# A change to a kernel

A Trainium2 kernel in raw Bass. Each change is traced through the code before it is run; then its result is given, and at the end why.

## The inputs

From the reference program:

~~~python
kernel_name = 'mk_decoder_preln_d2_seqx_r8_a91ad9'
~~~

The reference program's inputs, by name, type and shape:

~~~text
x: float32 [4, 256, 256]
itok_BxS_13_99985: int32 [4, 256]
ctx_2048: float32 [4, 256, 256]
L0_attn_Wq: float32 [256, 256]
L0_attn_bq: float32 [256]
L0_attn_Wk: float32 [64, 256]
L0_attn_bk: float32 [64]
L0_attn_Wv: float32 [64, 256]
L0_attn_bv: float32 [64]
L0_attn_Wo: float32 [256, 256]
L0_attn_bo: float32 [256]
L0_ffn_gate_w: float32 [8, 256]
L0_ffn_w1: float32 [8, 256, 352]
L0_ffn_w2: float32 [8, 176, 256]
L0_ffn_sw1: float32 [176, 256]
L0_ffn_sw2: float32 [176, 256]
L0_ffn_sw3: float32 [256, 176]
L1_attn_in_proj_w: float32 [2112, 256]
L1_attn_conv1d_weight: float32 [1536, 1, 4]
L1_attn_conv1d_bias: float32 [1536]
L1_attn_z_bias: float32 [512]
L1_attn_D: float32 [64]
L1_attn_out_proj_w: float32 [256, 512]
L1_ffn_gate_weight: float32 [8, 256]
L1_ffn_gate_up_weights: float32 [8, 352, 256]
L1_ffn_down_weights: float32 [8, 256, 176]
L1_ffn_shared_gate_up: float32 [704, 256]
L1_ffn_shared_down: float32 [256, 352]
~~~

## The kernel

This version passes the check below. Parts that the changes do not touch are left out, as marked.

~~~python
from contextlib import ExitStack
import numpy as np
import concourse.bass as bass
from concourse import mybir
ALU = mybir.AluOpType
ACT = mybir.ActivationFunctionType
AX = mybir.AxisListType
F32 = mybir.dt.float32
F32R = mybir.dt.float32r
BF16 = mybir.dt.bfloat16
I32 = mybir.dt.int32
U32 = mybir.dt.uint32
P = 128
B, L, D = 4, 256, 256
TOK = B * L
NT = L // P
KD = D // P
EPS = 1e-5
NH, HD = 16, 16
NKV = 4
QSCALE = HD ** -0.5
NEG = -1e30
SLOTS = 6
KQ = SLOTS * HD
VW = 32
VOCAB, E0 = 12500, 4
DVE_EXPERTS = 3
PER_EXPERT = VOCAB // E0
NE, FE = 8, 176
HALF = TOK // 2
TH = HALF // P
GU = 2 * FE
FH = FE // 2
WU = KD * GU + 2 * D
NBK = (2 * HALF + NE * (P - 1)) // P
SHARED = {"C": 1, "F": 2}
FIRST_EXPERT = {"C": 0, "F": 2}
FIRST_SHARED = {"C": NE, "F": 0}
UNITS = {s: NE + n for s, n in SHARED.items()}
SPLITS = {"C": (8, 4, 5, 6, 7, 0, 1, 2, 3), "F": (2, 3, 4, 5, 6, 7, 8, 9, 0, 1)}
SPLIT_EARLY = {"C": 5, "F": 8}
EARLY = KD * (384 + D) + E0 * KD * D + E0 * TOK // 2
AUX = 384 + D + NT * 320
WMOE = 3840
DI, NS, NG, NV = 512, 64, 8, 64
PV = DI // NV
CONV = DI + 2 * NG * NS
CT = CONV // P
KS = 4
NB = 12
HG = 4
NHG = NV // HG
PAIRS = CT // 2
BESIDE_C = 8
FIRST_PAIRS = 8
FIRST_SPLITS = (8, 11)
LATER_SPLITS = (4, 8)
REST = 1
SECOND_SPLITS = (6, 10)
LAG = 5
MUL_LAG = 2
UNIT_SLOTS = ((0, "cb", 0), (3, "state", 0), (3, "at", 1), (6, "y_t", -1), (7, "dz", 1), (8, "dz2", 1), (9, "dy_t", -1),
# ... lines 63 to 66 left out
COMB_SLOTS = (2, 3, 5, 6)
LATER_TURNS = (6, 9)
SECOND_STEPS = ((21, "dt_in"), (22, "dtc"), (23, "dt_p1"), (24, "dt_a1"), (25, "dt_p2"), (26, "dt_a2"), (27, "dt_p3"), (28, "dt_a3"),
                (29, "dt_sum"), (33, "acum"), (34, "acumc"), (37, "last"), (38, "lastc"), (39, "dec_in"), (40, "dec_exp"),
                (41, "ap_hi"), (42, "ap_mid"), (43, "ap_lo"), (44, "ddt"))
BESIDE_C_STEPS = ((4, "dt_in"), (4, "dtc"), (4, "dt_p1"), (5, "dt_a1"), (5, "dt_p2"), (5, "dt_a2"), (6, "dt_p3"), (6, "dt_a3"),
                  (6, "dt_sum"), (7, "acum"), (7, "acumc"), (8, "last"), (8, "lastc"), (8, "dec_in"), (9, "dec_exp"),
                  (9, "ap_hi"), (9, "ap_mid"), (10, "ap_lo"), (10, "ddt"))
PAIR_SLOTS = (((1, "din"), (2, "din2"), (3, "ev"), (5, 1), (6, 2), (8, 3), (9, "th"), (10, "silu")),
              ((4, "din"), (5, "din2"), (6, "ev"), (9, 1), (10, 2), (11, 3), (12, "th"), (13, "silu")),
              ((10, "din"), (11, "din2"), (12, "ev"), (13, 1), (14, 2), (15, 3), (16, "th"), (18, "silu")))
RR = 3 + 3 * HG
GH = NHG // 2
RA = HG * 3 * GH
LOADS_IN_E = {(0, 2): (0,), (0, 6): (1, 2), (0, 10): (3,), (1, 2): (4,), (1, 6): (5, 6), (1, 10): (7,), (2, 2): (8,), (2, 6): (9,)}
SPLITS_IN_E = {(0, 8): (0,), (1, 0): (1,), (1, 4): (2,), (1, 8): (3,), (2, 0): (4,), (2, 4): (5,), (2, 8): (6,), (3, 1): (7,)}
def blocks(s):
    routed = [[("r", hf, j) for j in range(NBK)] for hf in range(2)]
    shared = [[("sh", t, n) for t in range(4 * hf, 4 * hf + 4) for n in range(SHARED[s])] for hf in range(2)]
    order = shared[0] + routed[0] + routed[1] + shared[1] if s == "C" else routed[0] + routed[1] + shared[0] + shared[1]
    return [(s, *b) for b in order]
def schedule(stages):
    steps = []
    after = {s: stages[i + 1] if i + 1 < len(stages) else None for i, s in enumerate(stages)}
    def norm(s, b):
        if after[s] is not None:
            steps.append(("ln", after[s], b))
    def turn(s, b):
        if s is not None and s != "E":
            steps.append(("lt", s, b))
    for b in range(B):
        steps.append(("ln", stages[0], b))
        turn(stages[0], b)
    late, last_norm = [], []
    beside_c = BESIDE_C if "D" in stages and stages[stages.index("D") - 1:stages.index("D")] == "C" else 0
    if stages[0] == "B":
        steps.append(("tokens", "B", 0))
    def din(m):
        steps.extend((kind, "D", divmod(m, PAIRS)) for kind in ("din", "din2", "ev"))
    def taps(m):
        steps.extend(("tap", "D", (*divmod(m, PAIRS), k)) for k in range(1, KS))
    def silu(m):
        steps.append(("th", "D", divmod(m, PAIRS)))
        steps.append(("silu", "D", divmod(m, PAIRS)))
    for s in stages:
        steps.append(("switch", s, 0))
        nxt = after[s]
        if s in "AE":
# ... lines 115 to 132 left out
            for b in range(B):
                for k in range(NB):
# ... lines 135 to 146 left out
                        steps.append(("o_t", s, b - 1))
                    if k == 3 and b:
                        steps.append(("o", s, b - 1))
                        if s == "A" or b < 3:
                            norm(s, b - 1)
                    if k == 2 and b == 0 and nxt == "B":
                        steps.append(("tokens", "B", 0))
                    if k == 6:
                        steps.append(("y_t", s, (b, 0)))
                    if k == 5 and s == "E" and b == 3:
                        norm(s, b - 1)
                    if k == (7 if s == "E" and b < 3 else 9) and b:
                        turn(nxt, b - 1)
                    if s == "E" and nxt == "F":
                        steps.extend(("wload", nxt, i) for i in LOADS_IN_E.get((b, k), ()))
                        steps.extend(("wsplit", nxt, i) for i in SPLITS_IN_E.get((b, k), ()))
                        if (b, k) == (2, 8):
                            steps.append(("gate", nxt, 0))
                        if (b, k) == (2, 10):
                            steps.extend((("rank", nxt, 0), ("route", nxt, 0), ("send", nxt, 0)))
                if b + 1 < B:
                    steps.append(("m_t", s, b + 1))
                steps.append(("y_t", s, (b, 1)))
                if b + 2 < B:
                    steps.append(("stack_t", s, b + 2))
            steps.append(("o_t", s, B - 1))
            steps.append(("o", s, B - 1))
            norm(s, B - 1)
            late.append((nxt, B - 1))
        elif s == "B":
            steps.append(("b_mask", s, 0))
            while late:
                turn(*late.pop(0))
            steps.append(("b_mask", s, 1))
            steps.append(("b_h", s, 0))
            steps.append(("b_h", s, 1))
            steps.extend(("wload", nxt, i) for i in range(UNITS["C"]))
            for b in range(B):
                steps.extend(("wsplit", nxt, i) for i in ((0, 1), (2,), (3,), (4,))[b])
                steps.append(("b_y", s, b))
                if b == 2:
                    turn(nxt, 0)
                    turn(nxt, 1)
                    steps.append(("gate", nxt, 0))
                if b == 3:
                    steps.extend((("rank", nxt, 0), ("route", nxt, 0), ("send", nxt, 0)))
                if b < 2:
                    norm(s, b)
            late.extend((nxt, b) for b in (2, 3))
        elif s in "CF":
            bl = blocks(s)
            n = len(bl)
            last_of = {hf: max(q for q, b in enumerate(bl) if b[1] == "r" and b[2] == hf) for hf in range(2)}
            events = {}
            def at_step(q, *what):
                events.setdefault(q, []).extend(what)
            for i in range(SPLIT_EARLY[s], UNITS[s]):
                at_step((i - SPLIT_EARLY[s]) // 2 if s == "C" else 2 + 2 * (i - SPLIT_EARLY[s]), ("wsplit", s, i))
            if s == "C":
                for b in (2, 3):
                    at_step(b + 1, ("ln", s, b))
                    at_step(b + 3, ("lt", s, b))
            else:
                at_step(0, *(("lt", *l) for l in late))
            late = []
            at_step(8 if s == "C" else 2, ("gate", s, 1))
            at_step(11 if s == "C" else 5, ("rank", s, 1), ("route", s, 1), ("send", s, 1))
            for hf in range(2):
                q = last_of[hf] + 4
                held = s == "C" and hf
                if not held:
                    at_step(q, *(("gath", s, (hf, m)) for m in range(8)))
                    for m in range(8):
                        at_step(q + 2 + m // 2, ("comb", s, (hf, m)))
                    if nxt:
                        at_step(q + 3, ("ln", nxt, 2 * hf))
                        at_step(q + 5, ("ln", nxt, 2 * hf + 1))
            if nxt == "D":
                q = last_of[0] + 4
                at_step(4, ("d_init", nxt, 0))
                at_step(q + 5, ("lt", nxt, 0))
                at_step(q + 7, ("lt", nxt, 1))
                for j, kind in BESIDE_C_STEPS:
                    at_step(q + 7 + (j - 4) * 3 // 2, (kind, nxt, 0))
                for m in range(beside_c):
                    j = q + 6 + m if m < 6 else q + 9 + m - 6
                    j = (q + 6, q + 7, q + 8, q + 9, q + 10, q + 11, q + 12, q + 13)[m]
                    at_step(j, *((kind, nxt, divmod(m, PAIRS)) for kind in ("din", "din2", "ev")))
                    at_step(j + 1, *(("tap", nxt, (*divmod(m, PAIRS), k)) for k in range(1, KS)))
                    at_step(j + 2, *((kind, nxt, divmod(m, PAIRS)) for kind in ("th", "silu")))
            steps.extend(("ld", s, q) for q in range(5))
            steps.extend(("bx", s, q) for q in range(2))
# ... lines 239 to 261 left out
            def put(slot, kind, key):
                slots.setdefault(slot, []).append((kind, s, key))
# ... lines 264 to 313 left out
    def fill(ring, *key):
        at[ring][key] = len(at[ring])
# ... lines 316 to 366 left out
def decoder(nc, A, out, stages="ABCDEF"):
    steps = schedule(stages)
    at = number(steps)
    with ExitStack() as ctx:
        def sb(name, shape, dt=F32):
            return ctx.enter_context(nc.sbuf_tensor("s_" + name, shape, dt))
        def ps(name):
            return ctx.enter_context(nc.psum_tensor(name, [P, 512], F32))
        def sem(name):
            return ctx.enter_context(nc.semaphore(name))
        bank = [ps(f"bank{i}") for i in range(8)]
        V = bank[0:2]
        AR = [bank[2], bank[3], bank[6]]
        S = bank[2:4]
        R = bank[6]
        O = bank[4:6]
        T = bank[7]
        G = bank[0:4]
        Y = bank[5:7]
        XB = bank[2]
        HB = bank[3:5]
# ... lines 388 to 400 left out
        ARENA = 26176
        WIN = ARENA + EARLY + AUX + WMOE
        WOUT = WIN + KD * (CONV + DI + NV)
        HI = {"C": ARENA + KD * (384 + D) - 2 * UNITS["C"] * WU, "F": WOUT + DI // P * D - 2 * UNITS["F"] * WU}
        LO = {s_: HI[s_] + UNITS[s_] * WU for s_ in "CF"}
        NR, NYB, NGB = 3, 3, 4
        WORK = {"C": ARENA + EARLY, "F": 0}
        SPLIT_AT = {s_: WORK[s_] + (NGB + NR + NYB) * D for s_ in "CF"}
        def over(name, base, size, dtype=F32R):
            with ExitStack() as lent:
                lent.enter_context(nc.sbuf_tensor("s_below_" + name, [P, base], F32))
                return lent.enter_context(nc.sbuf_tensor("s_" + name, [P, size], dtype))
# ... lines 413 to 456 left out
        def cut(words, dt=F32, parts=P):
            a = arena[0:parts, at_[0]:at_[0] + words]
            at_[0] += words
            assert at_[0] <= ARENA, at_
            return a if dt is F32 else a.bitcast(dt)
        qf = cut(2 * 512).rearrange("p (c n) -> p c n", c=2)
        stk = cut(2 * 32 * KQ // 2, BF16).rearrange("p (c h s d) -> p c h s d", c=2, h=32, s=SLOTS)
        QT = cut(2 * NH * L // 2, BF16).rearrange("p (c h q) -> p c h q", c=2, h=NH)
        KT = cut(2 * NH * L // 2, BF16).rearrange("p (c h q) -> p c h q", c=2, h=NH)
# ... lines 466 to 469 left out
        MT = cut(L // 2, BF16, 2 * NH)
        NPT = 4
        PT = cut(NPT * 512).rearrange("p (c n) -> p c n", c=NPT)
# ... lines 473 to 486 left out
        NRAW = 2
# ... lines 488 to 491 left out
        NU = B * NT
        AT = cut(2 * P // 2, BF16, RA).rearrange("p (i s) -> p i s", i=2)
        nAT = cut(2 * P // 2, BF16, RA).rearrange("p (i s) -> p i s", i=2)
        RS, RZ = NHG * HG * P // 2, NHG * P // 2
        rows_s = cut(RS, BF16, RR).rearrange("p (j g s) -> p j g s", j=HG, g=NHG)
        rows_z = cut(RZ, BF16, RR).rearrange("p (g z) -> p g z", g=NHG)
        XS = NHG * P
# ... lines 499 to 503 left out
        XD = cut(DI)
        Du = cut(2 * DI).rearrange("p (c n) -> p c n", c=2)
        CBs = cut(2 * NG * P).rearrange("p (c g s) -> p c g s", c=2, g=NG)
        NM = 8
        M4 = cut(4 * 512).rearrange("p (c n) -> p c n", c=4)
        M = [M4[:, c, :] if c < 4 else early[:, (c - 4) * 512:(c - 3) * 512] for c in range(NM)]
# ... lines 510 to 513 left out
        HV = NU * NV // 2
# ... lines 515 to 518 left out
        def half_of(i):
            return i // (NU // 2)
        def words(base, n, size):
            return [mega[:, base + size * i:base + size * (i + 1)] for i in range(n)]
        work = {}
        for s_, base in WORK.items():
            g0 = base + NGB * D
            small = ARENA + 1280 if s_ == "C" else base + 5120
            work[s_] = {
                "gathered": words(base, NGB, D), "rows": words(g0, NR, D), "yb": words(g0 + NR * D, NYB, D),
                **{name: [a[:, D * n:D * (n + 1)] for n in range(2)] for name, a in split[s_].items()},
                "sg": words(small, 2, FE), "act": words(small + 2 * FE, 2, FE)}
            assert g0 + 14 * D <= (WIN if s_ == "C" else HI["F"])
        assert 1280 + 4 * FE <= 2048
        def sems(names):
            return [sem(n) for n in names.split()]
        x_in, const_in, attn_in, ctx_in, tok_in, gate_in, mix_in, hot_in = sems(
            "x_in const_in attn_in ctx_in tok_in gate_in mix_in hot_in")
        NWI = 5
        w_in = [sem(f"w_in{i}") for i in range(NWI)]
        wh_ready, wl_pool, wl_dve, ah_ready, al_ready = sems("wh_ready wl_pool wl_dve ah_ready al_ready")
        stored, init, zero_in = sems("stored init zero_in")
        rows_in = [sem(f"rows_in{i}") for i in range(NR)]
        y_out = [sem(f"y_out{i}") for i in range(NYB)]
        g_in = [sem(f"g_in{i}") for i in range(NGB)]
        sent, bx_full, xh_ready, xl_ready, gu_full, sg_ready, act_ready, bat_full, dn_full, yb_ready, x_moved = sems(
            "sent bx_full xh_ready xl_ready gu_full sg_ready act_ready bat_full dn_full yb_ready x_moved")
        hot_ready, pos_ready = sems("hot_ready pos_ready")
        dv, ac, pl = sems("dv ac pl")
# ... lines 548 to 566 left out
        first = {s: i for i, s in enumerate(stages)}
# ... lines 568 to 571 left out
        def ln_index(s, b):
            return first[s] * B + b
        def attn_index(s, b):
            return attns.index(s) * B + b
        def xn_of(s, b):
            if s == "E":
                k = sum(t < s for t in turned) % 2
                return xnT[:, k].rearrange("p k t -> p (k t)").rearrange("p (n d) -> p n d", d=D)[:, NT * b:NT * b + NT, :]
            return xn[:, b % 2]
        def rounded_off(s, b):
            return xn[:, 0].rearrange("p t d -> p (t d)") if (s, b) == ("E", 0) and begun_in_d else r1
        info, routed_n, x_n, y_n = {}, 0, 0, 0
        for s_ in stages:
            if s_ in "CF":
                for q_, blk in enumerate(blocks(s_)):
# ... lines 587 to 589 left out
                    info[s_, q_] = dict(n=len(info), routed=routed, blk=blk, r=routed_n, x=x_n - (not new_x), new_x=new_x,
                                        y=y_n, new_y=new_x, end_y=end_y)
                    routed_n, x_n, y_n = routed_n + routed, x_n + new_x, y_n + end_y
        n_of_x, moves, move_at, last_move = {}, 0, {}, {}
        for key, f in info.items():
            n_of_x[f["x"]] = f["n"]
        for kind, s_, i_ in steps:
            if kind == "yst" and not info[s_, i_]["routed"] and info[s_, i_]["end_y"]:
                moves += 1
                move_at["sh", info[s_, i_]["y"]] = moves
                last_move[s_, info[s_, i_]["blk"][2] // NT] = moves
            if kind == "comb":
                moves += 1
                move_at[s_, i_] = moves
                last_move[s_, 2 * i_[0] + i_[1] // 4] = moves
        by_y = {f["y"]: f for f in info.values() if f["end_y"]}
        routed_in = {s_: sum(f["routed"] for (t_, _), f in info.items() if t_ == s_) for s_ in "CF"}
        gathers = {}
        for kind, s_, i_ in steps:
            if kind == "gath":
                gathers[s_, i_] = len(gathers)
        moves_before = {"C": 0, "F": max([v for k, v in move_at.items() if k[0] == "C"], default=0)}
        splits_before = {"C": 0, "F": UNITS["C"] * ("C" in first)}
        halves_before = {"C": 0, "F": 2 * ("C" in first)}
        early_before = {"C": 0, "F": SPLIT_EARLY["C"] * ("C" in first)}
        blocks_end = {s_: 1 + max([f["n"] for (t_, _), f in info.items() if t_ == s_], default=-1) for s_ in "CF"}
        y_end = {s_: 1 + max([f["y"] for (t_, _), f in info.items() if t_ == s_], default=-1) for s_ in "CF"}
        def xnT_of(s):
            return xnT[:, turned.index(s) % 2]
        def added(s, b):
            if s in "AE":
                return attn_added, attn_index(s, b) + 1
            if s == "B":
                return y_read, at["Y"][s, b] + 1
            if s in "CF":
                return x_moved, last_move[s, b]
            return v_read, at["V"]["dy", s, NT * b + 1] + 1
        def previous(s):
            if s == "D":
                return yb_ready, y_end["C"]
            return added(stages[first[s] - 1], B - 1)
        def before_d(engine):
            if beside_c and first["C"]:
                engine.wait_ge(*previous("C"))
            elif first["D"] and not beside_c:
                engine.wait_ge(*previous("D"))
        out_v = out.rearrange("b (t p) d -> p (b t) d", p=P)
        xd = [nc.dram_tensor(f"xd{hf}", (NBK * P, D), F32).ap() for hf in range(2)]
        yd = [nc.dram_tensor(f"yd{hf}", (NBK * P, D), F32).ap() for hf in range(2)]
        x_v = A["x"].rearrange("b (t p) d -> p (b t) d", p=P)
        ctx_v = A["ctx"].rearrange("b (t p) d -> p (b t) d", p=P)
        def row(name, n):
            return A[name].rearrange("(a n) -> a n", a=1).to_broadcast([P, n])
        block = ctx.enter_context(nc.Block())
        first_moe = next(s_ for s_ in stages if s_ in "CF")
        def y_stored(s, hf, slot):
            last = max(f["y"] for (t_, _), f in info.items() if t_ == s and f["routed"] and f["blk"][2] == hf)
            return sum(1 for y_, f in by_y.items() if y_ <= last and f["routed"] and y_ % NYB == slot)
        def move_of_gather(k):
            return move_at[next(key for key, n_ in gathers.items() if n_ == k)]
        def stage_of(ring, key):
            return key[0] if ring == "Y" else key[1]
        def stack_end(k, t):
            return at["A"]["stack_t", attns[k // B], k % B, t, 2]
        @block.sync
        def _(sp):
# ... lines 656 to 678 left out
            for kind, s, i in steps:
                if kind == "wload":
# ... lines 681 to 685 left out
                    if w >= NWI:
                        sp.wait_ge(wh_ready, w - NWI + 1)
                    sp.dma_start(wraw[s][:, WU * SPLITS[s][i]:WU * (SPLITS[s][i] + 1)], A["w" + s][SPLITS[s][i]]).then_inc(w_in[w % NWI], 16)
                elif kind == "ld":
                    f = info[s, i]
# ... lines 691 to 700 left out
                elif kind == "yst":
# ... lines 702 to 705 left out
                    if s == "F" and j == 0 and hf == 0 and "C" in first:
                        sp.wait_ge(x_moved, moves_before["F"])
                    sp.wait_ge(yb_ready, f["y"] + 1)
                    sp.dma_start(yd[hf][j * P:(j + 1) * P, :], work[s]["yb"][f["y"] % NYB]).then_inc(y_out[f["y"] % NYB], 16)
# ... lines 710 to 741 left out
        def _(pool):
            g = nc.gpsimd
            own = [0]
            def link(ins):
                own[0] += 1
                ins.then_inc(pl, 1)
                pool.wait_ge(pl, own[0])
            link(g.memset(mhalf[:, :], -0.5))
            for kind, s, i in steps:
# ... lines 751 to 754 left out
                elif kind == "switch" and s in "AE":
                    if first[s]:
                        pool.wait_ge(*previous(s))
                    pool.wait_ge(rstd_ready, B * (first[s] + 1) - (s == "E" and "D" in first))
                    if s == "E" and begun_in_d:
                        pool.wait_ge(stack_ready, NT * (attn_index(s, 0) + 1))
# ... lines 761 to 787 left out
                elif kind == "send":
                    if i == 0 and s == first_moe:
                        pool.wait_ge(zero_in, 32)
                    if s == "F" and "C" in first:
                        pool.wait_ge(bx_full, routed_in["C"])
                    pool.wait_ge(pos_ready, halves_before[s] + i + 1)
                    for t in range(TH):
                        b = 2 * i + t // NT
                        if t % NT == 0:
# ... lines 797 to 800 left out
                elif kind == "gath":
                    hf, m = i
                    k = gathers[s, i]
                    if m == 0:
                        for slot in range(NYB):
                            pool.wait_ge(y_out[slot], 16 * y_stored(s, hf, slot))
                    if k >= NGB:
                        pool.wait_ge(x_moved, move_of_gather(k - NGB))
                    g.indirect_dma_start(work[s]["gathered"][k % NGB], None, yd[hf],
                                         bass.IndirectOffsetOnAxis(pos[:, hf, m:m + 1], 0)).then_inc(g_in[k % NGB], 16)
                elif kind == "wsplit":
                    if i >= SPLIT_EARLY[s] and s == "C":
                        continue
                    w = splits_before[s] + i
                    pool.wait_ge(wh_ready, w + 1)
                    u_ = SPLITS[s][i]
                    g.tensor_tensor(w2[s]["l"][:, WU * u_:WU * (u_ + 1)], wraw[s][:, WU * u_:WU * (u_ + 1)], w2[s]["h"][:, WU * u_:WU * (u_ + 1)].bitcast(F32), ALU.subtract
                                    ).then_inc(wl_pool, 1)
                elif kind == "b_mask":
                    pool.wait_ge(mask_ready, E0 - 2)
                    pool.wait_ge(t_read, at["T"]["lt", s, 2 * i + 1] + 1)
                    for e in range(DVE_EXPERTS, E0):
                        g.tensor_tensor(xm[:, i, e], xnT_of(s)[:, :, i * HALF:(i + 1) * HALF],
# ... lines 824 to 877 left out
        def _(act):
            a = nc.scalar
            own = [0]
            def link(ins):
                own[0] += 1
                ins.then_inc(ac, 1)
                act.wait_ge(ac, own[0])
            def start(s):
                if first[s]:
                    act.wait_ge(*previous(s))
            for kind, s, i in steps:
                if kind == "switch":
                    start(s)
                elif kind == "lt":
                    act.wait_ge(t_full, at["T"]["lt", s, i] + 1)
                    a.copy(xnT_of(s)[:, :, i * L:(i + 1) * L], T[:, :].rearrange("p (k q) -> p k q", k=KD)
                           ).then_inc(t_read, 1)
# ... lines 895 to 939 left out
                elif kind == "gate":
                    act.wait_ge(t_full, at["T"]["gate", s, i] + 1)
                    h = 2 * (s == "F" and "C" in first) + i
                    if h:
                        act.wait_ge(pos_ready, h)
                    a.copy(lg[:, :, :], T[:, 0:TH * NE].rearrange("p (t e) -> p t e", t=TH)).then_inc(t_read, 1)
                    act.wait_ge(gsub_ready, h + 1)
                    a.activation(g2[:, :, :], g1[:, :, :], ACT.Exp).then_inc(gexp_ready, 1)
                elif kind == "wsplit":
                    w = splits_before[s] + i
                    u_ = SPLITS[s][i]
                    act.wait_ge(w_in[w % NWI], 16 * (w // NWI + 1))
                    a.copy(w2[s]["h"][:, WU * u_:WU * (u_ + 1)], wraw[s][:, WU * u_:WU * (u_ + 1)]).then_inc(wh_ready, 1)
                elif kind == "gu":
                    n = info[s, i]["n"]
                    act.wait_ge(gu_full, n + 1)
                    if n >= 2:
                        act.wait_ge(act_ready, n - 1)
                    a.activation(work[s]["sg"][n % 2], G[n % 2][:, 0:FE], ACT.Silu).then_inc(sg_ready, 1)
                elif kind == "bat":
                    n = info[s, i]["n"]
# ... lines 961 to 964 left out
                elif kind == "bx":
# ... lines 966 to 973 left out
                    else:
                        t = f["blk"][2]
                        act.wait_ge(t_read, at["T"]["lt", s, t // NT] + 1)
                        src = xnT_of(s)[:, :, t * P:(t + 1) * P]
                    dst = work[s]["xh"][f["x"] % 2]
# ... lines 979 to 982 left out
                elif kind == "dn":
# ... lines 984 to 987 left out
                    if f["y"] >= NYB:
                        p_ = by_y[f["y"] - NYB]
                        if p_["routed"]:
                            act.wait_ge(y_out[f["y"] % NYB], 16 * sum(1 for y_, g_ in by_y.items() if y_ <= p_["y"]
                                                                    and g_["routed"] and y_ % NYB == f["y"] % NYB))
                        else:
                            act.wait_ge(x_moved, move_at["sh", p_["y"]])
                    a.copy(work[s]["yb"][f["y"] % NYB], Y[f["y"] % 2][:, 0:D]).then_inc(yb_ready, 1)
                elif kind == "ev":
# ... lines 997 to 1096 left out
        def _(pe):
            mm = nc.tensor.matmul
            tr = nc.tensor.transpose
            def t_bank(*key):
                if at["T"][key]:
                    pe.wait_ge(t_read, at["T"][key])
                return T
            def v_bank(*key):
                n = at["V"][key]
                if n >= 2:
                    pe.wait_ge(v_read, n - 1)
                return V[n % 2]
            def a_bank(*key):
                n = at["A"][key]
                if n >= 3:
                    pe.wait_ge(a_read, n - 2)
                return AR[n % 3]
            def o_bank(*key):
                n = at["O"][key]
                if n >= 2:
                    pe.wait_ge(o_read, n - 1)
                return O[n % 2]
            def s_bank(*key):
                n = at["S"][key]
                if n >= 2:
                    pe.wait_ge(e_read, n - 1)
                return S[n % 2]
            def r_bank(*key):
                if at["R"][key]:
                    pe.wait_ge(r_read, at["R"][key])
                return R
# ... lines 1128 to 1133 left out
                bk = O[at["O"]["ssd", s, u] % 2]
                quarter, h = divmod(hg, HG)
                for j in range(HG):
                    ins = mm(bk[j * 32:(j + 1) * 32, quarter * P:(quarter + 1) * P],
                             xsp[u % 2][:, quarter, h, j, :, :].rearrange("p q w -> p (q w)"),
                             M[k % NM][:, j * P:(j + 1) * P], start=(h == 0), stop=(h == HG - 1), skip_group_check=True)
                ins.then_inc(m_used, 1)
            offsets = {}
            def splits_needed(s, routed):
                if s == "C":
                    return (SPLIT_EARLY[s], UNITS[s] - SPLIT_EARLY[s]) if routed else (1, 0)
                return early_before[s] + (SPLIT_EARLY[s] if routed else UNITS[s]), 0
            pe.wait_ge(const_in, 64)
            for kind, s, i in steps:
                if kind == "switch":
                    if first[s]:
                        pe.wait_ge(*previous(s))
                        for ring, read in (("V", v_read), ("A", a_read), ("O", o_read), ("G", g_read),
                                           ("Y", y_read), ("S", e_read), ("R", r_read)):
                            done = sum(1 for key in at[ring] if stage_of(ring, key) in first
                                       and first[stage_of(ring, key)] < first[s])
                            if done:
                                pe.wait_ge(read, done)
# ... lines 1157 to 1162 left out
                    if s == "D":
                        pe.wait_ge(mix_in, 96)
                elif kind == "lt":
                    n = ln_index(s, i)
                    bk = t_bank("lt", s, i)
                    pe.wait_ge(xn_ready, n + 1)
                    for k in range(KD):
# ... lines 1170 to 1173 left out
                elif kind == "qkv_mm" and s == "A":
                    i, t = i
                    pe.wait_ge(t_read, at["T"]["lt", s, i] + 1)
                    bk = v_bank("qkv_mm", s, i, t)
                    for k in range(KD):
# ... lines 1179 to 1326 left out
                elif kind == "gate":
                    bk = t_bank("gate", s, i)
                    pe.wait_ge(t_read, at["T"]["lt", s, 2 * i + 1] + 1)
                    for t in range(TH):
                        for k in range(KD):
# ... lines 1332 to 1407 left out
                elif kind == "din":
# ... lines 1409 to 1412 left out
                    else:
                        bk, full = r_bank("din", s, b, j), r_full
                    pe.wait_ge(t_read, at["T"]["lt", s, b] + 1)
                    for k in range(KD):
                        mm(bk[:, 0:L], win[:, k, 2 * j * P:(2 * j + 1) * P],
# ... lines 1418 to 1433 left out
                elif kind == "dt_in":
                    bk = t_bank("dt_in", s, i)
                    pe.wait_ge(mix_in, 96)
                    pe.wait_ge(t_read, at["T"]["lt", s, 2 * i + 1] + 1)
                    for n in range(NU // 2):
                        u = NU // 2 * i + n
# ... lines 1440 to 1526 left out
        def _(dve):
            v = nc.vector
            own = [0]
            def link(ins):
                own[0] += 1
                ins.then_inc(dv, 1)
                dve.wait_ge(dv, own[0])
            dve.wait_ge(x_in, 64)
            for kind, s, i in steps:
                if kind == "ln":
                    n = ln_index(s, i)
                    c = n % 2
                    if first[s]:
                        dve.wait_ge(*added(stages[first[s] - 1], i))
                    for t in range(NT):
                        link(v.bn_stats(stats[:, c, t, :], x[:, NT * i + t, :]))
# ... lines 1543 to 1546 left out
                    if s != "E":
                        others = [None] + [p_ for p_ in stages[:first[s]] if p_ != "E"]
                        before, b_ = (s, i - 2) if i >= 2 else (others[-1], i + 2)
                        if before:
                            dve.wait_ge(t_full, at["T"]["lt", before, b_] + 1)
                            if before in "CF":
                                dve.wait_ge(sent, 128 * (halves_before[before] + b_ // 2 + 1))
# ... lines 1554 to 1557 left out
                elif kind == "qkv_split":
# ... lines 1559 to 1573 left out
                    else:
                        if k % B == 0:
                            dve.wait_ge(ctx_in, 32)
                        if i == 0 and begun_in_d:
                            dve.wait_ge(xs_ready, PAIRS * B)
                            dve.wait_ge(v_read, at["V"]["state", "D", NT * (B - 1) - 1, 1] + 1)
                            dve.wait_ge(t_full, at["T"]["lt", "D", B - 1] + 1)
                        dve.wait_ge(xn_ready, ln_index(s, i) + 1)
                        v.tensor_scalar(qf[:, t, 0:D], xn_of(s, i)[:, t, :], QSCALE, None, ALU.mult)
# ... lines 1583 to 1662 left out
                elif kind == "b_mask":
                    dve.wait_ge(t_read, at["T"]["lt", s, 2 * i + 1] + 1)
                    for e in range(DVE_EXPERTS):
                        v.tensor_tensor(xm[:, i, e], xnT_of(s)[:, :, i * HALF:(i + 1) * HALF],
# ... lines 1667 to 1685 left out
                elif kind == "gate":
                    h = halves_before[s] + i
                    if h == 0:
                        dve.wait_ge(gate_in, 64)
                    dve.wait_ge(t_read, at["T"]["gate", s, i] + 1)
                    wide = [P, TH, NE]
                    link(v.tensor_reduce(gs[:, :], lg[:, :, :], AX.X, ALU.max))
# ... lines 1693 to 1703 left out
                    v.tensor_tensor(hot[:, :, :].rearrange("p (t m) e -> p t m e", m=2), io,
                                    topf[:, :, :].unsqueeze(3).to_broadcast([P, TH, 2, NE]), ALU.is_equal).then_inc(hot_ready, 1)
                    w_ = wts[:, i]
                    if s == "C":
# ... lines 1708 to 1713 left out
                elif kind == "rank":
                    dve.wait_ge(t_full, at["T"]["rank", s, i] + 1)
                    v.tensor_copy(rk[:, :], T[:, 0:(2 * TH + 1) * NE]).then_inc(t_read, 1)
                elif kind == "route":
                    dve.wait_ge(t_read, at["T"]["rank", s, i] + 1)
                    n_e = rk[:, 2 * TH * NE:(2 * TH + 1) * NE]
                    sq = rt4[:, :].rearrange("p (a b) -> p a b", a=NE)
                    four = consts[:, 0:4].unsqueeze(1).to_broadcast([P, NE, 4])
# ... lines 1722 to 1728 left out
                    link(v.tensor_tensor(nb[:, 2, :], nb[:, 0, :], nb[:, 1, :], ALU.add))
                    m3 = rk[:, 0:2 * TH * NE].rearrange("p (m e) -> p m e", e=NE)
                    link(v.scalar_tensor_tensor(m3, nb[:, 1, :].unsqueeze(1).to_broadcast([P, 2 * TH, NE]), float(P), m3,
                                                ALU.mult, ALU.add))
                    link(v.tensor_tensor(m3, m3, hot[:, :, :], ALU.mult))
                    link(v.tensor_reduce(posf[:, :], m3, AX.X, ALU.add))
                    v.tensor_copy(pos[:, i, :], posf[:, :])
                    link(v.tensor_tensor(le[:, :, :], nb[:, 2, :].unsqueeze(1).to_broadcast([P, NBK, NE]),
                                         consts[:, 4 + 2 * NE:4 + 2 * NE + NBK].unsqueeze(2).to_broadcast([P, NBK, NE]), ALU.is_le))
                    link(v.tensor_reduce(ebf[:, :], le[:, :, :], AX.X, ALU.add))
                    link(v.tensor_scalar(ebf[:, :], ebf[:, :], float(NE - 1), float(WU), ALU.min, ALU.mult))
                    v.tensor_scalar(eb[:, i, :], ebf[:, :], float(FIRST_EXPERT[s] * WU), None, ALU.add).then_inc(pos_ready, 1)
                elif kind == "wsplit":
                    if i < SPLIT_EARLY[s] or s == "F":
                        continue
                    w = splits_before[s] + i
                    dve.wait_ge(wh_ready, w + 1)
                    u_ = SPLITS[s][i]
                    v.tensor_tensor(w2[s]["l"][:, WU * u_:WU * (u_ + 1)], wraw[s][:, WU * u_:WU * (u_ + 1)], w2[s]["h"][:, WU * u_:WU * (u_ + 1)].bitcast(F32), ALU.subtract
                                    ).then_inc(wl_dve, 1)
                elif kind == "gu":
                    n = info[s, i]["n"]
                    dve.wait_ge(sg_ready, n + 1)
                    if n >= 2:
                        dve.wait_ge(bat_full, n - 1)
                    v.tensor_tensor(work[s]["act"][n % 2], G[n % 2][:, FE:GU], work[s]["sg"][n % 2], ALU.mult
                                    ).then_inc(act_ready, 1)
                elif kind == "bat":
# ... lines 1757 to 1760 left out
                elif kind == "bx":
                    f = info[s, i]
                    if not f["new_x"]:
                        continue
                    dve.wait_ge(xh_ready, f["x"] + 1)
                    dst, hi = (work[s][name][f["x"] % 2] for name in ("xl", "xh"))
                    if f["routed"]:
                        v.tensor_tensor(dst, XB[:, 0:2 * P], hi.bitcast(F32), ALU.subtract).then_inc(xl_ready, 1)
                    else:
                        t = f["blk"][2]
                        v.tensor_tensor(dst.rearrange("p (k t) -> p k t", k=KD), xnT_of(s)[:, :, t * P:(t + 1) * P],
                                        hi.bitcast(F32).rearrange("p (k t) -> p k t", k=KD), ALU.subtract).then_inc(xl_ready, 1)
                elif kind == "yst":
                    f = info[s, i]
                    if f["routed"] or not f["end_y"]:
                        continue
                    t = f["blk"][2]
                    dve.wait_ge(yb_ready, f["y"] + 1)
                    v.tensor_tensor(x[:, t, :], x[:, t, :], work[s]["yb"][f["y"] % NYB], ALU.add).then_inc(x_moved, 1)
                elif kind == "comb":
                    hf, m = i
                    k = gathers[s, i]
                    t = TH * hf + m // 2
                    dve.wait_ge(g_in[k % NGB], 16 * (k // NGB + 1))
                    if m % 2:
                        dve.wait_ge(x_moved, move_at[s, (hf, m - 1)])
                    elif s == "F" or hf == 1:
                        dve.wait_ge(x_moved, move_at[s, i] - 1)
                    v.scalar_tensor_tensor(x[:, t, :], work[s]["gathered"][k % NGB], wts[:, hf, m // 2, m % 2:m % 2 + 1],
                                           x[:, t, :], ALU.mult, ALU.add).then_inc(x_moved, 1)
                elif kind == "d_init":
                    before_d(dve)
# ... lines 1793 to 1898 left out
                    def quarters(a):
                        return a.rearrange("p (j g f) -> p g j f", j=HG, g=HG)
# ... lines 1901 to 1911 left out
def layouts(inp):
    bf = np.dtype("bfloat16")
    f = {k: np.asarray(v) for k, v in inp.items()}
    def rows(w):
        return np.ascontiguousarray(w.reshape(-1, P, w.shape[1]).transpose(1, 0, 2))
# ... lines 1917 to 1929 left out
    }
    def unit(gate, up, down):
        gu = np.concatenate([gate, up], 1).reshape(KD, P, GU).transpose(1, 0, 2).reshape(P, KD * GU)
        dn = np.pad(down.reshape(2, FH, D), ((0, 0), (0, P - FH), (0, 0))).transpose(1, 0, 2).reshape(P, 2 * D)
        return np.concatenate([gu, dn], 1)
    w1, w2 = f["L0_ffn_w1"], f["L0_ffn_w2"]
    arrays["wC"] = np.ascontiguousarray(np.stack(
        [unit(w1[e, :, :FE], w1[e, :, FE:], w2[e]) for e in range(NE)]
        + [unit(f["L0_ffn_sw1"].T, f["L0_ffn_sw2"].T, f["L0_ffn_sw3"].T)]))
    gu, sgu, dn = f["L1_ffn_gate_up_weights"], f["L1_ffn_shared_gate_up"], f["L1_ffn_down_weights"]
    fs, sdn = sgu.shape[0] // 2, f["L1_ffn_shared_down"]
    arrays["wF"] = np.ascontiguousarray(np.stack(
        [unit(sgu[n * FE:(n + 1) * FE].T, sgu[fs + n * FE:fs + (n + 1) * FE].T, sdn[:, n * FE:(n + 1) * FE].T)
         for n in range(fs // FE)]
        + [unit(gu[e, :FE].T, gu[e, FE:].T, dn[e].T) for e in range(NE)]))
    i = np.arange(P)
    arrays["ident"] = np.eye(P, dtype=np.float32)
    arrays["identb"] = np.eye(P).astype(bf)
    later = np.where(i[None, :] > i[:, None], NEG, 0.0)
    arrays["masks"] = np.concatenate([np.zeros((P, P)), later], 1).astype(bf)
    arrays["maskt"] = later.T.astype(bf)
    inv = np.float32(10000.0) ** (np.float32(-2.0) * np.arange(HD // 2, dtype=np.float32) / np.float32(HD))
    theta = np.arange(L, dtype=np.float32)[:, None] * inv[None, :].astype(np.float32)
    turn = np.tile(np.cos(theta) + np.sin(theta), (1, 2)).astype(np.float32)
    arrays["rope"] = np.ascontiguousarray(np.concatenate([np.tile(turn * np.float32(QSCALE), (1, NH)), np.tile(turn, (1, NKV))],
                                                         1).reshape(NT, P, -1).transpose(1, 0, 2))
    arrays["consts"] = np.tile(np.concatenate([P * np.arange(4), np.arange(NE), np.zeros(NE), np.arange(NBK)]
# ... lines 1957 to 1959 left out
    arrays["iota"] = np.tile(np.arange(NE, dtype=np.float32), (P, 1))
    arrays["tri"] = np.stack([-(i[:, None] <= i[None, :]).astype(np.float32), -np.ones((P, P), np.float32)], 1)
    arrays["onehot"] = np.tile(np.repeat(np.eye(HG), 3, 0)[:, :, None, None], (1, 1, NHG, P)).astype(bf)
    arrays["ones3"] = np.ones((3, NHG, P)).astype(bf)
    return arrays
def kernel(**inputs):
    import concourse.bacc as bacc
    from concourse.bass_utils import run_bass_kernel_spmd
    nc = bacc.Bacc("TRN2", target_bir_lowering=False, num_devices=1)
    arrays = layouts(inputs)
    args = {n: nc.dram_tensor(f"in_{n}", a.shape, mybir.dt.from_np(a.dtype), kind="ExternalInput").ap()
            for n, a in arrays.items()}
    out = nc.dram_tensor("out_x", (B, L, D), F32, kind="ExternalOutput").ap()
    decoder(nc, args, out)
    r = run_bass_kernel_spmd(nc, [{f"in_{n}": a for n, a in arrays.items()}], core_ids=[0])
    return r.results[0]["out_x"]
~~~

## The check

Each version is built for the chip and then run in the instruction-level simulator with its race detector on. The run must end, and the outputs must be finite and agree with the reference within bounds. A version can fail by a data race, a semaphore race, a deadlock, NaN or inf, wrong values, a read of memory that it has not written, or a refusal by the build. The simulator fills memory that was never written with NaN and refuses most reads of bytes that still belong to an earlier tile. The race detector takes semaphore waits and drains, with what follows from them, as order. Queue order serves between TensorE's matmuls and transposes, except in the row-tile case below; on another engine it does not order a compute instruction's write after an earlier compute instruction's read, whatever the distance. It also counts as data races, when nothing orders them, two engines on one PSUM bank and 32-partition quadrant, reads included; two matmuls from different row tiles of one tiling mode into one bank and quadrant; and two Pool instructions in which different Q7 cores both read or both write the same 16 partitions, the cores being counted from each operand's start partition. A wait on an engine's compute instruction covers its earlier compute instructions. Most reads of SBUF or PSUM bytes last written under another tensor's name are refused, padding included.

## Change 1, to the kernel above

~~~diff
--- before.py
+++ after.py
@@ -34,11 +34,12 @@
 WU = KD * GU + 2 * D
 NBK = (2 * HALF + NE * (P - 1)) // P
 SHARED = {"C": 1, "F": 2}
-FIRST_EXPERT = {"C": 0, "F": 2}
-FIRST_SHARED = {"C": NE, "F": 0}
+FIRST_EXPERT = {"C": 0, "F": 0}
+FIRST_SHARED = {"C": NE, "F": NE}
 UNITS = {s: NE + n for s, n in SHARED.items()}
-SPLITS = {"C": (8, 4, 5, 6, 7, 0, 1, 2, 3), "F": (2, 3, 4, 5, 6, 7, 8, 9, 0, 1)}
-SPLIT_EARLY = {"C": 5, "F": 8}
+SPLITS = {"C": (8, 4, 5, 6, 7, 0, 1, 2, 3), "F": (8, 9, 2, 3, 4, 5, 6, 7, 0, 1)}
+POOL_SPLITS = {"C": (0, 1, 2, 3, 4), "F": (0, 1, 4, 6, 8)}
+SPLIT_EARLY = {"C": 5, "F": 4}
 EARLY = KD * (384 + D) + E0 * KD * D + E0 * TOK // 2
 AUX = 384 + D + NT * 320
 WMOE = 3840
@@ -79,11 +80,11 @@
 GH = NHG // 2
 RA = HG * 3 * GH
 LOADS_IN_E = {(0, 2): (0,), (0, 6): (1, 2), (0, 10): (3,), (1, 2): (4,), (1, 6): (5, 6), (1, 10): (7,), (2, 2): (8,), (2, 6): (9,)}
-SPLITS_IN_E = {(0, 8): (0,), (1, 0): (1,), (1, 4): (2,), (1, 8): (3,), (2, 0): (4,), (2, 4): (5,), (2, 8): (6,), (3, 1): (7,)}
+SPLITS_IN_E = {(3, 1): (0,), (3, 3): (1,), (3, 6): (2,), (3, 9): (3,)}
 def blocks(s):
     routed = [[("r", hf, j) for j in range(NBK)] for hf in range(2)]
     shared = [[("sh", t, n) for t in range(4 * hf, 4 * hf + 4) for n in range(SHARED[s])] for hf in range(2)]
-    order = shared[0] + routed[0] + routed[1] + shared[1] if s == "C" else routed[0] + routed[1] + shared[0] + shared[1]
+    order = shared[0] + routed[0] + routed[1] + shared[1]
     return [(s, *b) for b in order]
 def schedule(stages):
     steps = []
@@ -153,17 +154,17 @@
                         steps.append(("tokens", "B", 0))
                     if k == 6:
                         steps.append(("y_t", s, (b, 0)))
-                    if k == 5 and s == "E" and b == 3:
-                        norm(s, b - 1)
-                    if k == (7 if s == "E" and b < 3 else 9) and b:
+                    if k == (7 if s == "E" else 9) and b and not (s == "E" and b == 3):
                         turn(nxt, b - 1)
                     if s == "E" and nxt == "F":
                         steps.extend(("wload", nxt, i) for i in LOADS_IN_E.get((b, k), ()))
                         steps.extend(("wsplit", nxt, i) for i in SPLITS_IN_E.get((b, k), ()))
-                        if (b, k) == (2, 8):
+                        if (b, k) == (3, 0):
                             steps.append(("gate", nxt, 0))
-                        if (b, k) == (2, 10):
-                            steps.extend((("rank", nxt, 0), ("route", nxt, 0), ("send", nxt, 0)))
+                        if (b, k) == (3, 2):
+                            steps.extend((("rank", nxt, 0), ("route", nxt, 0)))
+                        if (b, k) == (3, 3):
+                            steps.append(("send", nxt, 0))
                 if b + 1 < B:
                     steps.append(("m_t", s, b + 1))
                 steps.append(("y_t", s, (b, 1)))
@@ -171,8 +172,9 @@
                     steps.append(("stack_t", s, b + 2))
             steps.append(("o_t", s, B - 1))
             steps.append(("o", s, B - 1))
-            norm(s, B - 1)
-            late.append((nxt, B - 1))
+            if s == "A":
+                norm(s, B - 1)
+                late.append((nxt, B - 1))
         elif s == "B":
             steps.append(("b_mask", s, 0))
             while late:
@@ -201,16 +203,13 @@
             def at_step(q, *what):
                 events.setdefault(q, []).extend(what)
             for i in range(SPLIT_EARLY[s], UNITS[s]):
-                at_step((i - SPLIT_EARLY[s]) // 2 if s == "C" else 2 + 2 * (i - SPLIT_EARLY[s]), ("wsplit", s, i))
-            if s == "C":
-                for b in (2, 3):
-                    at_step(b + 1, ("ln", s, b))
-                    at_step(b + 3, ("lt", s, b))
-            else:
-                at_step(0, *(("lt", *l) for l in late))
+                at_step((i - SPLIT_EARLY[s]) // 2 if s == "C" else i - SPLIT_EARLY[s], ("wsplit", s, i))
+            for b in (2, 3):
+                at_step(b + 1, ("ln", s, b))
+                at_step(b + 3, ("lt", s, b))
             late = []
-            at_step(8 if s == "C" else 2, ("gate", s, 1))
-            at_step(11 if s == "C" else 5, ("rank", s, 1), ("route", s, 1), ("send", s, 1))
+            at_step(8, ("gate", s, 1))
+            at_step(11, ("rank", s, 1), ("route", s, 1), ("send", s, 1))
             for hf in range(2):
                 q = last_of[hf] + 4
                 held = s == "C" and hf
@@ -534,7 +533,7 @@
             return [sem(n) for n in names.split()]
         x_in, const_in, attn_in, ctx_in, tok_in, gate_in, mix_in, hot_in = sems(
             "x_in const_in attn_in ctx_in tok_in gate_in mix_in hot_in")
-        NWI = 5
+        NWI = 10
         w_in = [sem(f"w_in{i}") for i in range(NWI)]
         wh_ready, wl_pool, wl_dve, ah_ready, al_ready = sems("wh_ready wl_pool wl_dve ah_ready al_ready")
         stored, init, zero_in = sems("stored init zero_in")
@@ -611,7 +610,9 @@
         moves_before = {"C": 0, "F": max([v for k, v in move_at.items() if k[0] == "C"], default=0)}
         splits_before = {"C": 0, "F": UNITS["C"] * ("C" in first)}
         halves_before = {"C": 0, "F": 2 * ("C" in first)}
-        early_before = {"C": 0, "F": SPLIT_EARLY["C"] * ("C" in first)}
+        pool_before, dve_before = {"C": 0, "F": 0}, {"C": 0, "F": 0}
+        if "C" in first:
+            pool_before["F"], dve_before["F"] = len(POOL_SPLITS["C"]), UNITS["C"] - len(POOL_SPLITS["C"])
         blocks_end = {s_: 1 + max([f["n"] for (t_, _), f in info.items() if t_ == s_], default=-1) for s_ in "CF"}
         y_end = {s_: 1 + max([f["y"] for (t_, _), f in info.items() if t_ == s_], default=-1) for s_ in "CF"}
         def xnT_of(s):
@@ -809,7 +810,7 @@
                     g.indirect_dma_start(work[s]["gathered"][k % NGB], None, yd[hf],
                                          bass.IndirectOffsetOnAxis(pos[:, hf, m:m + 1], 0)).then_inc(g_in[k % NGB], 16)
                 elif kind == "wsplit":
-                    if i >= SPLIT_EARLY[s] and s == "C":
+                    if i not in POOL_SPLITS[s]:
                         continue
                     w = splits_before[s] + i
                     pool.wait_ge(wh_ready, w + 1)
@@ -1140,9 +1141,9 @@
                 ins.then_inc(m_used, 1)
             offsets = {}
             def splits_needed(s, routed):
-                if s == "C":
-                    return (SPLIT_EARLY[s], UNITS[s] - SPLIT_EARLY[s]) if routed else (1, 0)
-                return early_before[s] + (SPLIT_EARLY[s] if routed else UNITS[s]), 0
+                n = UNITS[s] if routed else SHARED[s]
+                on_pool = sum(i_ in POOL_SPLITS[s] for i_ in range(n))
+                return pool_before[s] + on_pool, dve_before[s] + n - on_pool
             pe.wait_ge(const_in, 64)
             for kind, s, i in steps:
                 if kind == "switch":
@@ -1739,7 +1740,7 @@
                     link(v.tensor_scalar(ebf[:, :], ebf[:, :], float(NE - 1), float(WU), ALU.min, ALU.mult))
                     v.tensor_scalar(eb[:, i, :], ebf[:, :], float(FIRST_EXPERT[s] * WU), None, ALU.add).then_inc(pos_ready, 1)
                 elif kind == "wsplit":
-                    if i < SPLIT_EARLY[s] or s == "F":
+                    if i in POOL_SPLITS[s]:
                         continue
                     w = splits_before[s] + i
                     dve.wait_ge(wh_ready, w + 1)
@@ -1939,9 +1940,9 @@
     gu, sgu, dn = f["L1_ffn_gate_up_weights"], f["L1_ffn_shared_gate_up"], f["L1_ffn_down_weights"]
     fs, sdn = sgu.shape[0] // 2, f["L1_ffn_shared_down"]
     arrays["wF"] = np.ascontiguousarray(np.stack(
-        [unit(sgu[n * FE:(n + 1) * FE].T, sgu[fs + n * FE:fs + (n + 1) * FE].T, sdn[:, n * FE:(n + 1) * FE].T)
-         for n in range(fs // FE)]
-        + [unit(gu[e, :FE].T, gu[e, FE:].T, dn[e].T) for e in range(NE)]))
+        [unit(gu[e, :FE].T, gu[e, FE:].T, dn[e].T) for e in range(NE)]
+        + [unit(sgu[n * FE:(n + 1) * FE].T, sgu[fs + n * FE:fs + (n + 1) * FE].T, sdn[:, n * FE:(n + 1) * FE].T)
+           for n in range(fs // FE)]))
     i = np.arange(P)
     arrays["ident"] = np.eye(P, dtype=np.float32)
     arrays["identb"] = np.eye(P).astype(bf)
~~~

### Trace

1. The diff in order.
 - Constants: F's expert and shared unit numbers, `SPLITS["F"]`, new `POOL_SPLITS`, `SPLIT_EARLY["F"]` 8 to 4. These touch weight offsets in `wraw` and `w2`.
 - `SPLITS_IN_E`: four splits, all in batch 3 of E.
 - `blocks`: F takes C's order, so `info`, the `yb` ring and the `x_moved` numbering change.
 - E's schedule: norms 2 and 3 and turn 2 of F leave E, and so does the `late` entry for turn 3; gate, rank, route and send move to b=3.
 - F's events: splits 4..9 at q=0..5, `ln`/`lt` 2 and 3 at q=3..6, gate at 8, rank at 11.
 - `NWI` 5 to 10: semaphores `w_in`.
 - `pool_before`, `dve_before`, `splits_needed`, and both `wsplit` filters: `wl_pool`, `wl_dve`.
 - `wF` is stacked experts first.

2. Unit numbering. `wF` holds experts at 0..7 and shared units at 8, 9. `FIRST_EXPERT` is 0 and `FIRST_SHARED` is NE=8. `eb` adds 0*WU, so expert e selects unit e. Every unit 0..9 occurs once in the new `SPLITS["F"]`. Consistent.

3. Do the weight loads still match their semaphores? C has w=0..8 and F has w=9..18. w=9 uses `w_in[9]` up to 16; w=10 uses `w_in[0]` up to 32 after `wh_ready` reaches 1; w=18 uses `w_in[8]` after `wh_ready` reaches 9, which is all of C's splits. The ACT wait `16 * (w // NWI + 1)` gives 16 and 32. No load waits on an F split, so the later splits in E make no cycle.

4. Split counts. For C, shared needs n=1: (1, 0); routed needs 9: (5, 4). For F, shared needs n=2, positions 0 and 1, both Pool: (7, 4). Routed needs 10: Pool positions 0, 1, 4, 6, 8 give 10, DVE positions 2, 3, 5, 7, 9 give 9. Both engines skip complementary sets and wait for `wh_ready >= w+1`. All of F's splits are scheduled by q=5, ahead of the first routed block at 8.

5. Do the early high parts overwrite live arena words? WIN is 36672, WOUT 40896, and HI["F"] = 41920 - 24320 = 17600. E now writes units 8, 9, 2, 3: words 27328..29760 and 20032..22464. Previously units 2..9 were written during E starting at (0, 8), so each of these four now comes at (3, 1) or later. Units 4..7, 0, 1 come after ACT's `start("F")`, which waits for E's last add. The raw layout and the lines guarding the loads are partly left out; the printed lines show no new overlap.

6. E to F activations. `ln` F 0 and 1 remain at k=3 of b=1, 2, and `lt` F 0 and 1 at k=7 of b=1, 2 as before. `ln` F 2 waits for `t_full` of `lt` F 0 and for `sent` of half 0. That send is scheduled at (3, 3) and needs `lt` 0 and 1, gate, rank and route, besides C's `bx_full` count, all from earlier steps, so no wait depends on a later step. E's `late` entry is gone, and `lt` 2 and 3 occur exactly once. Gate 1 at q=8 follows both.

7. Does the F tail still reach all events? NBK = (1024+1016)//128 = 15. F has 8+15+15+8 = 46 blocks, `last_of[1]` = 37, gathers at 41, combines at 43, 44, 45, 46. The loop is left out, but in C n = 38 and `BESIDE_C_STEPS` reaches q+7+9 = 22+16 = 38 = n. The passing code needs that step, so step n is issued and 46 is reached.

8. First shared half: `yst` adds into x tiles 0..3 with only `yb_ready` as its wait. Who orders E's earlier write of x? DVE's `ln` F 0 and 1 waited on `added("E", 0)` and `added("E", 1)`. The reads made by the norm precede `lt`, `bx` and hence `yb_ready`. The first combine of half 0 waits for `move_at - 1`, which covers these adds.

9. Second shared half against the combines of half 1, both on x tiles 4..7. C holds half 1's combines back (`held`); F does not. Blocks 38..45 are shared, ending tiles 4, 5, 6, 7 at 39, 41, 43, 45. Combines of tiles 4..7 are issued at 43, 44, 45, 46. So adds and combines now interleave.
 - A combine after an add is guarded by `x_moved >= move_at[s, i] - 1`.
 - An add after a combine has only `dve.wait_ge(yb_ready, f["y"] + 1)`.

10. Does `yb_ready` carry the combine indirectly? ACT's `dn` waits on the result three earlier. For tiles 4, 5, 6 that is routed, hence `y_out` only. For tile 7 it is tile 4's add, issued before or around the first combine. Neither reaches comb (1, 7), nor tile 6's second combine (1, 5). In the old order, the shared adds of tiles 5, 6 and 7 came behind shared adds whose move counts already took in the combines of their tile.

11. Issue order depends on the left-out lag of `yst`.
 - Lag 3: tile 6's add is at 46, after comb (1, 5) at 45. It is unguarded if it precedes step 46's combines. Otherwise tile 5's add at 44 immediately follows its own combine.
 - Lag 2: tile 7's add is at 47, after comb (1, 7) at 46, and tile 6's add shares step 45 with its combines.
 - Lag 1: only tile 7 shares a step, and adding first would be guarded.
 A DVE split in `bat` could carry order if it is issued after the combine; for tile 6 at lag 3, block 43's would normally be issued before step 45. The Trainium skill's VectorE page says a same-engine read after write is not made safe by the pipeline drain, and an unguarded add here reads and rewrites x right after the combine wrote it.

12. Other places. `y_stored` filters on y order, and the `yb` ring uses `by_y` throughout, so reordering blocks keeps those counts right. `yd0` is first written after `moves_before["F"]`. The final stores are in left-out lines.

13. Weighing: numbering, split counts and load semaphores close. The one opening is `yst` of the second shared half after a combine of the same x tile, on one engine with no `x_moved` wait. It is met at the likely lags of two or three steps, and escaped only by a favourable order in left-out lines. The forecast is a data race on x near the end of F.

Verdict before the run: it fails with a data race (chance of passing: 40 in 100).

### Result

The version failed with a data race.

~~~text
RaceCondition: Single-core race (core 0)
READ(s_x) without proper synchronization with prior op WRITE(s_x) which is DVE instruction #1361, but this READ is only synchronized with DVE instructions through #1360.
Prior Instruction I-15118 : DVE TensorScalarPtr wait:S[x_moved]>=46 out=[dt.float32@s_x_set+1792:[[2048, 128], [1, 256]]] in=[dt.float32@s_mega_set+768:[[41920, 128], [1, 256]], dt.float32@s_wts_set+15:[[16, 128], [1, 1]], dt.float32@s_x_set+1792:[[2048, 128], [1, 256]]] op0=AluOpType.mult reverse0=False op1=AluOpType.add reverse1=False apply_transpose=False is_tensor_scalar_addr=False is_scalar_tensor_tensor=True is_tensor_tensor_scan=False negate_second_output=False  update:S[x_moved]++1
Current Instruction I-15120 : DVE TensorTensor wait:S[yb_ready]>=76 out=[dt.float32@s_x_set+1792:[[2048, 128], [1, 256]]] in=[dt.float32@s_x_set+1792:[[2048, 128], [1, 256]], dt.float32@s_mega_set+1792:[[41920, 128], [1, 256]]] op=AluOpType.add  update:S[x_moved]++1
~~~

## Trying a fix

Steps 9 and 10 found it. The prior write is comb (1, 7) on x tile 7 (`s_x_set+1792`, `wts` column 15), move 47 behind `x_moved>=46`. The read is F's last shared add, y=75, which waits only for `yb_ready>=76`. It needs `x_moved>=47`.

~~~diff
--- before.py
+++ after.py
@@ -1778,4 +1778,6 @@
                     t = f["blk"][2]
                     dve.wait_ge(yb_ready, f["y"] + 1)
+                    if move_at["sh", f["y"]] > 1:
+                        dve.wait_ge(x_moved, move_at["sh", f["y"]] - 1)
                     v.tensor_tensor(x[:, t, :], x[:, t, :], work[s]["yb"][f["y"] % NYB], ALU.add).then_inc(x_moved, 1)
                 elif kind == "comb":
~~~

`move_at` numbers adds and combines in step order, and DVE issues them in that order. Each shared add now waits for every earlier move, including both combines of its tile. The wait names only earlier DVE work, so it adds no cycle. The message concerns move 48 of 48, so little of F remains unseen. A risk is the left-out final store or a wrong value from the new unit order, neither likely. Chance of passing: 89 in 100.

The patched version passed the check.

The patched version passed, and the patch cures the fault; it was not run on a chip. It adds more order than needed: every shared add but the first waits for all earlier moves, those of C and of F's first half too, and those on other tiles. "including both combines of its tile" does not hold for all adds: those of the first halves precede their combines, and at a lag of two or three steps so does tile 4's add in F's second half, issued at step 41 or 42 before the combines of step 43. The printed lines show no other place to mend.

## Why change 1 failed

The Trainium skill's VectorE page gives the rule: the pipeline drain does not make a same-engine read after write safe, and a semaphore wait does. Before the change, half 1's combines stood at steps 35 to 38 and its shared blocks ended at 39 to 45, so later waits on DVE work likely covered them. By that page a chip could read stale `x`.

The trace in hindsight. Steps 9 to 11 decided it, and what they say of this interleaving and of `yb_ready` holds. The exact `yst` lag in step 11 rested on left-out lines. The result settles that tile 7's add is issued after its second combine, which fits a lag of two, and also a lag of one with the combines issued first. Step 11's case of tile 6 is not reported, and the patched version's wait covers that tile as well. The split counts of step 4, (7, 4) and (10, 9), and the load waits of step 3 recount as stated, and the patched version passes with them and with the arena words of step 5 unchanged.

To carry over. When a block order is changed so that two kinds of read-add-write on one tile swap or interleave on VectorE, check for each tile that whichever operation comes later is ordered after the earlier one's write, in both directions: by its own semaphore wait, by an explicit drain between them, or by other waits from which that order follows.
